# A change to a kernel

A Trainium2 kernel in raw Bass. Each change is traced through the code before it is run; then its result is given, and at the end why.

## The inputs

From the reference program:

~~~python
kernel_name = 'mk_gnn_ffn_d4_gnn_r32_7aec33'
~~~

The reference program's inputs, by name, type and shape:

~~~text
x: float32 [3125, 256]
src: int32 [53125]
dst: int32 [53125]
edge_attr_3: float32 [53125, 3]
edge_weight: float32 [53125]
L0_gnn_W_neigh: float32 [256, 256]
L0_gnn_W_self: float32 [256, 256]
L0_gnn_b_self: float32 [256]
L0_ffn_attention_mask: float32 [8, 1, 1, 128]
L0_ffn_wr: float32 [256, 1]
L0_ffn_br: float32 [1]
L0_ffn_w1: float32 [256, 1024]
L0_ffn_b1: float32 [1024]
L0_ffn_w2: float32 [1024, 256]
L0_ffn_b2: float32 [256]
L1_gnn_W: float32 [256, 256]
L1_gnn_a_src: float32 [8, 32]
L1_gnn_a_dst: float32 [8, 32]
L1_gnn_edge_W: float32 [256, 3]
L1_gnn_edge_b: float32 [256]
L1_gnn_bias: float32 [256]
L1_ffn_gate_w: float32 [256, 8]
L1_ffn_gate_b: float32 [8]
L1_ffn_w1: float32 [8, 256, 1024]
L1_ffn_b1: float32 [8, 1024]
L1_ffn_w2: float32 [8, 1024, 256]
L1_ffn_b2: float32 [8, 256]
L2_gnn_weight_l: float32 [256, 256]
L2_gnn_bias_l: float32 [256]
L2_gnn_weight_r: float32 [256, 256]
L2_gnn_bias_r: float32 [256]
L2_ffn_gamma: float32 [256]
L2_ffn_beta: float32 [256]
L2_ffn_Wr: float32 [256, 8]
L2_ffn_br: float32 [8]
L2_ffn_W1: float32 [8, 256, 512]
L2_ffn_b1: float32 [8, 512]
L2_ffn_W2: float32 [8, 512, 256]
L2_ffn_b2: float32 [8, 256]
L3_gnn_W1: float32 [256, 128]
L3_gnn_b1: float32 [128]
L3_gnn_W2: float32 [128, 256]
L3_gnn_b2: float32 [256]
L3_ffn_W1: float32 [256, 1024]
L3_ffn_b1: float32 [1024]
L3_ffn_Wg: float32 [1024, 8]
L3_ffn_bg: float32 [8]
L3_ffn_Wd: float32 [8, 1024, 256]
L3_ffn_bd: float32 [8, 256]
~~~

## The kernel

This version passes the check below. Parts that the changes do not touch are left out, as marked.

~~~python
import concourse.bass as bass
from concourse import mybir
from concourse.bass import ds
from contextlib import ExitStack
F32, I32, U32 = mybir.dt.float32, mybir.dt.int32, mybir.dt.uint32
ALU, ACT, AX = mybir.AluOpType, mybir.ActivationFunctionType, mybir.AxisListType
P = 128
NODES, D = 3125, 256
EDGES = 53125
NT = 26
ROWS = NT * P
FULL = NODES // P
REST = NODES - FULL * P
ET = 416
U = 16
H = U // 2
Q = 4
# ... lines 18 to 25 left out
TC = ET // 4
# ... lines 27 to 29 left out
def tensors(nc, g, stack):
    def sb(name, shape, dt=F32):
        return stack.enter_context(nc.sbuf_tensor(g.tag + name, shape, dt))
# ... lines 33 to 37 left out
    g.srcc = sb("src_cols", [P, ET + H], I32)
    g.dstc = sb("dst_cols", [P, ET], I32)
    g.local = sb("dst_local", [P, ET + 8])
    g.window = sb("dst_window", [1, ET], I32)
    g.ident = sb("identity", [P, P])
    g.iota = sb("iota_row", [P, 2 * P])
    g.ones = sb("ones", [P, P])
# ... lines 45 to 49 left out
    g.first_dst = sb("first_dst", [TC, 4])
    g.cell, g.repeats = sb("count_cell", [P, ET], I32), sb("repeats", [P, ET], BF16)
    g.counts = nc.dram_tensor("edge_counts", (SRC * CELLS, 1), BF16).ap()
    g.counts_in = [nc.alloc_semaphore(f"counts_in{k}") for k in range(2)]
    g.share_cell, g.shares = sb("share_cell", [P, ET], I32), sb("shares", [P, ET])
    g.weights = nc.dram_tensor("edge_weights", (CELLS * SRC, 1), F32).ap()
    g.weights_in = [nc.alloc_semaphore(f"weights_in{k}") for k in range(2)]
    g.ps = [stack.enter_context(nc.psum_tensor(f"bank{b}", [P, 512], F32)) for b in range(8)]
def load_graph(nc, g, a):
    with ExitStack() as stack:
        sem = lambda n: nc.alloc_semaphore(g.tag + n)
        x_cleared, x_loaded, idx_loaded = sem("x_cleared"), sem("x_loaded"), sem("idx_loaded")
        consts, ident0, win = sem("consts"), sem("ident_cleared"), sem("win_ready")
        win_sum, step = sem("win_sum"), sem("window_step")
        wi = stack.enter_context(nc.sbuf_tensor(g.tag + "window_tile", [1, ET], I32))
# ... lines 65 to 85 left out
        def _(dve):
            nc.vector.memset(g.x[:, FULL:NT, :], 0.0).then_inc(x_cleared, 1)
            nc.vector.memset(g.ones[:, :], 1.0).then_inc(consts, 1)
# ... lines 89 to 92 left out
            nc.vector.tensor_scalar(wi[:, :], g.dstc[0:1, :], 7, None, ALU.logical_shift_right).then_inc(step, 1)
# ... lines 94 to 100 left out
        def _(pe):
            pe.wait_ge(win, 1)
            pe.wait_ge(consts, 7)
            nc.tensor.matmul(g.ps[0][:, 0:ET], g.ones[0:1, :], df[0:1, :], start=True, stop=True).then_inc(win_sum, 1)
# ... lines 105 to 118 left out
def layer_norm(nc, g, table, meanwhile=None):
    with ExitStack() as stack:
        sem = lambda n: nc.alloc_semaphore(g.tag + n)
        stat, aggr, root, inv, shifted, normed, scaled, stored = (sem("ln_" + n) for n in ("stat", "aggr", "root", "inv", "shifted", "normed", "scaled", "stored"))
# ... lines 123 to 163 left out
        def _(sp):
# ... lines 165 to 170 left out
            sp.dma_start(table.rearrange("(t p) d -> p t d", p=P), g.xn[:, :, :]).then_inc(stored, 16)
            sp.wait_ge(stored, 16)
def copy_indices(nc, g, act, i, idx, copied, used):
    for h in range(2):
        act.wait_ge(used, U * i + (h + 1) * H)
        nc.scalar.activation(idx[:, h * H:(h + 1) * H], g.srcc[:, ds(U * i + h * H, H)], ACT.Copy).then_inc(copied, 1)
def copy_next_indices(nc, g, act, i, h, idx, copied, used):
    act.wait_ge(used, U * i + (h + 2) * H)
    nc.scalar.activation(idx[:, (1 - h) * H:(2 - h) * H], g.srcc[:, ds(U * i + (h + 1) * H, H)], ACT.Copy).then_inc(copied, 1)
def gather_sources(nc, g, pool, table, rows, idx, copied, used, claimed, gathered):
    with nc.gpsimd.Fori(0, ET // U) as i:
        for u in range(U):
            if u % H == 0:
                pool.wait_ge(copied, 2 * i + u // H + 1)
            pool.wait_ge(used, U * i + u + 1)
            pool.sem_inc(claimed, 1)
            nc.gpsimd.indirect_dma_start(rows[:, u, :], None, table,
                                         bass.IndirectOffsetOnAxis(ap=idx[:, u:u + 1].bitcast(U32), axis=0)).then_inc(gathered[u], 16)
def turn_sums(nc, g, name, chunks, den_t=None, den=None):
    with ExitStack() as stack:
        turned, back = nc.alloc_semaphore(g.tag + name + "_turned"), [nc.alloc_semaphore(g.tag + name + f"_back{k}") for k in range(2)]
# ... lines 192 to 221 left out
def project(nc, g, name, weights, bias, width, stage, finish, chunks=2, meanwhile=None):
    K = len(weights)
    with ExitStack() as stack:
        sem = lambda n: nc.alloc_semaphore(g.tag + name + n)
        staged = [sem(f"_staged{k}") for k in range(K)]
        turned, lhs_ready, product, used = sem("_turned"), sem("_lhs_ready"), sem("_product"), sem("_used")
        rows = stack.enter_context(nc.sbuf_tensor(g.tag + name + "_rows", [P, 2, K, chunks * P], F32))
        lhs = stack.enter_context(nc.sbuf_tensor(g.tag + name + "_lhs", [P, 2, K * chunks * P], F32))
        block = stack.enter_context(nc.Block(g.tag + name))
        def staging(eng, who, t, s):
            for k in range(K):
                if stage[k][0] == who:
                    eng.wait_ge(turned, t + 1)
                    stage[k][1](rows[:, s, k, :], t).then_inc(staged[k], 1)
# ... lines 236 to 246 left out
        def _(pe):
            pe.sem_inc(turned, 2)
            pe.sem_inc(product, 2)
            def turn(i):
                for s in range(2):
                    t = 2 * i + s
                    pe.wait_ge(lhs_ready, t + 1)
                    for k in range(K):
                        pe.wait_ge(staged[k], t + 1)
                        for c in range(chunks):
                            last = nc.tensor.transpose(g.ps[s][:, (chunks * k + c) * P:(chunks * k + c + 1) * P],
                                                       rows[:, s, k, c * P:(c + 1) * P], g.ident[:, :])
                    last.then_inc(turned, 1)
            def multiply(i):
                for s in range(2):
                    t = 2 * i + s
                    pe.wait_ge(lhs_ready, t + 3)
                    pe.wait_ge(used, t + 1)
                    if bias is not None:
                        nc.tensor.matmul(g.ps[2 + s][:, 0:width], g.ones[0:1, :], bias, start=True, stop=False)
# ... lines 267 to 288 left out
        def _(dve):
            dve.sem_inc(used, 2)
# ... lines 291 to 293 left out
            def finish_pair(i):
                for s in range(2):
                    t = 2 * i + s
                    dve.wait_ge(product, t + 3)
                    finish(dve, g.ps[2 + s][:, 0:width], t, s).then_inc(used, 1)
# ... lines 299 to 303 left out
def load_weights(nc, g, name, pairs):
    with ExitStack() as stack:
        loaded = nc.alloc_semaphore(g.tag + name + "_loaded")
# ... lines 307 to 312 left out
def loads(nc, g, name, pairs):
    loaded = nc.alloc_semaphore(g.tag + name + "_loaded")
    def run(sp):
        for dst, src in pairs:
            sp.dma_start(dst, src).then_inc(loaded, 16)
        sp.wait_ge(loaded, 16 * len(pairs))
    return run
def rows_in(w, c=P):
    return w.rearrange("(c p) n -> p c n", p=c)
def across(v):
    return v.rearrange("(o n) -> o n", o=1).to_broadcast([P, v.shape[0]])
def layer0_gnn(nc, g, a, table):
    with ExitStack() as stack:
        sb = lambda n, s: stack.enter_context(nc.sbuf_tensor(g.tag + n, s, F32))
        w_self, w_neigh, b_self, inv = sb("w_self", [P, 2, D]), sb("w_neigh", [P, 2, D]), sb("b_self", [1, D]), sb("inv_deg", [P, NT])
        layer_norm(nc, g, table, loads(nc, g, "l0g", [(w_self[:, :, :], rows_in(a.l0g_w_self_t)), (w_neigh[:, :, :], rows_in(a.l0g_w_neigh_t)),
                                                      (b_self[:, :], a.l0g_b_self)]))
        layer0_sums(nc, g, a, table, w_self, b_self, inv)
# ... lines 331 to 354 stand in the diff
        high_i = sb("high_i", [P, ET], I32)
# ... lines 356 to 376 stand in the diff
            for to, of in clears[NG0:]:
                sp.dma_start(to, of).then_inc(zeroed, 16)
            sp.wait_ge(zeroed, 16 * len(clears))
        @block.gpsimd
        def _(pool):
            nc.gpsimd.iota(own[:, :], [[1, ET]], base=NODES, channel_multiplier=0, allow_small_or_imprecise_dtypes=True).then_inc(numbered, 1)
            for t in range(ET):
                if t >= U:
                    pool.wait_ge(summed, t - U + 1)
                nc.gpsimd.indirect_dma_start(rows[:, t % U, :], None, table,
                                             bass.IndirectOffsetOnAxis(ap=g.srcc[:, t:t + 1].bitcast(U32), axis=0)).then_inc(gathered[t % U], 16)
# ... lines 388 to 394 stand in the diff
                    t = c * G0 + k
                    at = 4 * (t % (2 * G0))
# ... lines 397 to 402 stand in the diff
                for c in range(2):
                    last = nc.tensor.transpose(g.ps[5][:, c * P:(c + 1) * P], g.xn[:, n, c * P:(c + 1) * P], g.ident[:, :])
                last.then_inc(turned, 1)
            def own_product(n):
                pe.wait_ge(lifted, n + 1)
                if n >= 1:
                    pe.wait_ge(used, n)
                nc.tensor.matmul(g.ps[7][:, 0:D], g.ones[0:1, :], b_self[0:1, :], start=True, stop=False)
                for c in range(2):
                    last = nc.tensor.matmul(g.ps[7][:, 0:D], xnt[:, c, n * P:(n + 1) * P], w_self[:, c, :], start=False, stop=(c == 1))
                last.then_inc(product, 1)
            pe.wait_ge(step, 4)
            nc.tensor.matmul(g.ps[7][:, 0:ET], pick_last[:, :], dstf[:, :], start=True, stop=True).then_inc(last_seen, 1)
            pe.wait_ge(step, 9)
            for t in range(ET):
                if t % SELF == 5 and t // SELF < NT:
                    turn(t // SELF)
                if t % SELF == 13 and t // SELF < NT:
# ... lines 421 to 432 stand in the diff
        def _(act):
            act.wait_ge(negated, 1)
            for t in range(ET):
                if t >= 2:
                    act.wait_ge(hot, t - 1)
                nc.scalar.activation(dist[:, t % 2, :], g.iota[:, 0:P], ACT.Abs, bias=minus_local[:, t:t + 1]).then_inc(far, 1)
                if t >= 4:
                    act.wait_ge(summed, t - 3)
                act.wait_ge(far, t + 1)
                nc.scalar.activation(onehot[:, t % 4, :], dist[:, t % 2, :], ACT.Relu, bias=g.ones[:, 0:1], scale=-1.0).then_inc(hot, 1)
                if t % SELF == 10 and t // SELF < NT:
                    n = t // SELF
                    act.wait_ge(turned, n + 1)
                    nc.scalar.activation(xnt[:, :, n * P:(n + 1) * P], g.ps[5][:, 0:D].rearrange("p (c n) -> p c n", c=2), ACT.Copy).then_inc(lifted, 1)
        @block.vector
        def _(dve):
            base = [nc.vector.alloc_register(g.tag + f"sum_base{u}") for u in range(G0)]
            nc.vector.tensor_scalar(minus_local[:, :], g.local[:, 0:ET], -1.0, None, ALU.mult).then_inc(negated, 1)
            nc.vector.memset(addends[:, :, 0:1], 1.0).then_inc(step, 1)
# ... lines 452 to 462 stand in the diff
            nc.vector.tensor_copy(g.first_dst[:, :], ri[:, 1, :].rearrange("k (c n) -> k c n", c=4)[:, :, 0]).then_inc(step, 1)
            nc.vector.memset(low[:, 0:1], 0.0).then_inc(step, 1)
            dve.wait_ge(step, 7)
            nc.vector.scalar_tensor_tensor(out=key[:, :], in0=dstf[:, :], scalar=4096.0, in1=srcf[:, :], op0=ALU.mult, op1=ALU.add).then_inc(step, 1)
            dve.wait_ge(last_seen, 1)
            nc.vector.tensor_tensor(low[:, 1:ET], dstf[:, 1:ET], g.ps[7][:, 0:ET - 1], ALU.is_equal).then_inc(step, 1)
            dve.wait_ge(numbered, 1)
            nc.vector.tensor_tensor(own[:, :], own[:, :], dstf[:, :], ALU.subtract).then_inc(step, 1)
            dve.wait_ge(step, 10)
            nc.vector.tensor_tensor(own[:, :], own[:, :], low[:, :], ALU.mult).then_inc(step, 1)
            nc.vector.tensor_copy(high[:, :], high_i[:, :]).then_inc(step, 1)
            dve.wait_ge(step, 12)
            nc.vector.tensor_tensor(own[:, :], own[:, :], dstf[:, :], ALU.add).then_inc(step, 1)
            nc.vector.scalar_tensor_tensor(out=low[:, :], in0=high[:, :], scalar=-float(P), in1=dstf[:, :], op0=ALU.mult, op1=ALU.add).then_inc(step, 1)
            dve.wait_ge(step, 14)
            nc.vector.scalar_tensor_tensor(out=low_cell[:, :], in0=srcf[:, :], scalar=float(CELLS), in1=own[:, :], op0=ALU.mult, op1=ALU.add).then_inc(step, 1)
            dve.wait_ge(step, 15)
            nc.vector.scalar_tensor_tensor(out=own[:, :], in0=own[:, :], scalar=float(SRC), in1=srcf[:, :], op0=ALU.mult, op1=ALU.add).then_inc(step, 1)
            dve.wait_ge(step, 16)
            nc.vector.tensor_copy(g.cell[:, :], low_cell[:, :]).then_inc(step, 1)
            nc.vector.tensor_copy(g.share_cell[:, :], own[:, :]).then_inc(step, 1)
            dve.wait_ge(weights_in, 16)
            part = lambda k: addends[:, :, k:k + 1].rearrange("p t o -> p (t o)")
            nc.vector.tensor_copy(part(1), edge_w[:, :]).then_inc(step, 1)
            dve.wait_ge(step, 19)
            nc.vector.tensor_tensor(left[:, :], edge_w[:, :], part(1), ALU.subtract).then_inc(step, 1)
            dve.wait_ge(step, 20)
            nc.vector.tensor_copy(part(2), left[:, :]).then_inc(step, 1)
            dve.wait_ge(step, 21)
            nc.vector.tensor_tensor(part(3), left[:, :], part(2), ALU.subtract).then_inc(step, 1)
            dve.wait_ge(step, 22)
            dve.wait_ge(cleared, 2)
# ... lines 495 to 504 stand in the diff
                else:
                    nc.vector.tensor_tensor(high_hot[:, s, :, :], g.iota[:, 0:NT].unsqueeze(1).to_broadcast([P, G0, NT]),
                                            cols(high).to_broadcast([P, G0, NT]), ALU.is_equal).then_inc(matched, 1)
            def share(c):
                dve.wait_ge(counted, c + 1)
                at, cols = 4 * G0 * (c % 2), slice(c * G0, (c + 1) * G0)
                sums = g.ps[4][:, at:at + 4 * G0].rearrange("p (t k) -> p t k", k=4)
                nc.vector.tensor_reduce(g.shares[:, cols], sums[:, :, 1:4], AX.X, ALU.add).then_inc(shared, 1)
                nc.vector.scalar_tensor_tensor(out=g.repeats[:, cols].unsqueeze(2), in0=dstf[:, cols].unsqueeze(2), scalar=float(NODES), in1=sums[:, :, 0:1],
                                               op0=ALU.is_lt, op1=ALU.mult).then_inc(shared, 1)
# ... lines 515 to 522 stand in the diff
                    n = t // SELF
                    dve.wait_ge(product, n + 1)
                    nc.vector.tensor_tensor(g.x[:, n, :], g.x[:, n, :], g.ps[7][:, 0:D], ALU.add).then_inc(used, 1)
                b = nc.vector.snap(base[t % G0], min_val=0, max_val=ROWS - P)
                dve.wait_ge(summed, t + 1)
# ... lines 528 to 534 stand in the diff
            nc.vector.tensor_scalar(inv[:, :], g.deg[:, :], 1.0, None, ALU.max).then_inc(done, 1)
            dve.wait_ge(done, 2)
            nc.vector.reciprocal(inv[:, :], inv[:, :]).then_inc(done, 1)
            dve.wait_ge(done, 3)
            dve.wait_ge(shared, 2 * NG0)
def layer0_neighbours(nc, g, w_neigh, inv):
    with ExitStack() as stack:
        product, added = nc.alloc_semaphore(g.tag + "nb_product"), nc.alloc_semaphore(g.tag + "nb_added")
        block = stack.enter_context(nc.Block(g.tag + "neighbours"))
        @block.tensor
        def _(pe):
            for t in range(NT):
                if t >= 8:
                    pe.wait_ge(added, t - 7)
                for c in range(2):
# ... lines 550 to 552 left out
        def _(dve):
            for t in range(NT):
                dve.wait_ge(product, t + 1)
                nc.vector.scalar_tensor_tensor(out=g.x[:, t, :], in0=g.ps[t % 8][:, 0:D], scalar=inv[:, t:t + 1], in1=g.x[:, t, :],
                                               op0=ALU.mult, op1=ALU.add).then_inc(added, 1)
            dve.wait_ge(added, NT)
def turn_nodes(nc, g, xnt):
    with ExitStack() as stack:
        turned, placed = nc.alloc_semaphore(g.tag + "turn_turned"), [nc.alloc_semaphore(g.tag + f"turn_placed{k}") for k in range(2)]
        block = stack.enter_context(nc.Block(g.tag + "turn_nodes"))
        placing = lambda t: (xnt[:, :, t * P:(t + 1) * P], g.ps[t % 4][:, 0:D].rearrange("p (c n) -> p c n", c=2))
# ... lines 564 to 585 left out
def layer0_ffn(nc, g, a, table):
    scratch = nc.dram_tensor("score_scratch", (ROWS,), F32).ap()
    with ExitStack() as stack:
        sb = lambda n, s: stack.enter_context(nc.sbuf_tensor(g.tag + n, s, F32))
        wr, br = sb("wr_rows", [P, D]), sb("br", [P, 1])
        w1, b1, w2, b2 = sb("l0_w1", [P, 2, H0]), sb("l0_b1", [P, H0 // P]), sb("l0_w2", [P, H0 // P, D]), sb("l0_b2", [1, D])
        scores, gate, srow, xnt = sb("scores", [P, NT]), sb("gate", [P, NT]), sb("score_row", [P, ROWS]), g.acct
        layer_norm(nc, g, None, loads(nc, g, "l0f", [(wr[:, :], across(a.l0f_wr)), (br[:, :], across(a.l0f_br)), (w1[:, :, :], rows_in(a.l0f_w1)),
                                 (b1[:, :], a.l0f_b1_cols), (w2[:, :, :], rows_in(a.l0f_w2)), (b2[:, :], a.l0f_b2)]))
        turn_nodes(nc, g, xnt)
        G = 2 * P
        NF = H0 // P
        with ExitStack() as s2:
            sem = lambda n: nc.alloc_semaphore(g.tag + "mod_" + n)
            ranked, selected, hidden, active, summed, used, passed = (sem(n) for n in
                ("ranked", "selected", "hidden", "active", "summed", "used", "passed"))
            above, ahead, same = (s2.enter_context(nc.sbuf_tensor(g.tag + n, [P, NT], F32)) for n in ("above", "ahead", "same"))
            junk = s2.enter_context(nc.sbuf_tensor(g.tag + "rank_junk", [P, 3, ROWS], F32))
            before = s2.enter_context(nc.sbuf_tensor(g.tag + "before", [P, P], F32))
            dot, scored, turned_scores, copied, stored, across_in = (sem(n) for n in ("dot", "scored", "turned_scores", "scores_copied", "scores_stored", "scores_across"))
            prod, score_rows = (s2.enter_context(nc.sbuf_tensor(g.tag + n, s, F32)) for n, s in (("router_prod", [P, 4, D]), ("score_rows", [NT, P])))
            ht = s2.enter_context(nc.sbuf_tensor(g.tag + "hidden_t", [P, NF, G], F32))
            block = s2.enter_context(nc.Block(g.tag + "mod_ffn"))
            @block.gpsimd
            def _(pool):
                nc.gpsimd.affine_select(out=before[:, :], in_=g.ones[:, :], compare_op=ALU.is_gt, fill=0.0, base=0,
# ... lines 612 to 616 left out
            def _(sp):
                sp.wait_ge(copied, 1)
                sp.dma_start(scratch.rearrange("(t p) -> t p", p=P), score_rows[:, :]).then_inc(stored, 16)
                sp.wait_ge(stored, 16)
                sp.dma_start(srow[:, :], across(scratch)).then_inc(across_in, 16)
            @block.tensor
            def _(pe):
# ... lines 624 to 626 left out
                for i in range(0, ROWS // G):
                    for f in range(NF):
                        pe.wait_ge(active, NF * i + f + 1)
                        for c in range(2):
                            last = nc.tensor.matmul(g.ps[f % 4][:, 0:G], w1[:, c, f * P:(f + 1) * P],
                                                    xnt[:, c, ds(i * G, G)], start=(c == 0), stop=(c == 1))
                        last.then_inc(hidden, 1)
                    for s in range(2):
                        pe.wait_ge(used, 2 * i + s + 1)
                        nc.tensor.matmul(g.ps[4 + s][:, 0:D], g.ones[0:1, :], b2[0:1, :], start=True, stop=False)
# ... lines 637 to 641 left out
                        last.then_inc(summed, 1)
            @block.scalar
            def _(act):
                act.sem_inc(active, 4)
                act.sem_inc(summed, 2)
                act.sem_inc(used, 2)
                for i in range(0, ROWS // G):
                    for f in range(NF):
                        act.wait_ge(hidden, NF * i + f + 5)
                        if f == 0:
                            act.wait_ge(summed, 2 * i + 2)
                        nc.scalar.activation(ht[:, f, :], g.ps[f % 4][:, 0:G], ACT.Gelu_apprx_tanh,
                                             bias=b1[:, f:f + 1]).then_inc(active, 1)
                    for s in range(2):
                        act.wait_ge(summed, 2 * i + s + 3)
                        nc.scalar.activation(g.acc[:, ds(2 * i + s, 1), :], g.ps[4 + s][:, 0:D], ACT.Copy).then_inc(used, 1)
            @block.vector
            def _(dve):
# ... lines 660 to 671 left out
                for t in range(FULL + 1):
# ... lines 673 to 684 left out
                    nc.vector.scalar_tensor_tensor(out=junk[:, 2, 0:w], in0=srow[:, t * P:t * P + w], scalar=scores[:, t:t + 1],
                                                   in1=before[:, 0:w], op0=ALU.is_equal, op1=ALU.mult,
                                                   accum_out=same[:, t:t + 1]).then_inc(ranked, 1)
                    n += 1
                for to in (above, ahead, same):
# ... lines 690 to 694 left out
                nc.vector.tensor_tensor(above[:, :], above[:, :], same[:, :], ALU.add).then_inc(selected, 1)
# ... lines 696 to 700 left out
                dve.wait_ge(used, NT + 2)
# ... lines 702 to 704 left out
HEADS, HD = 8, 32
# ... lines 706 to 711 left out
def layer1_gnn(nc, g, a, table):
    htable = nc.dram_tensor("gat_rows", (ROWS, HEADS + D), F32).ap()
    kept = nc.dram_tensor("kept_rows", (ET // Q, P, Q, D), F32).ap()
    with ExitStack() as stack:
        sb = lambda n, s, d=F32: stack.enter_context(nc.sbuf_tensor(g.tag + n, s, d))
        alpha, bias = sb("alpha", [P, ET, HEADS]), sb("bias", [P, D])
        dst = g.acc[:, :, :].rearrange("p t d -> p (t d)")[:, 0:CE + 2].bitcast(I32)
# ... lines 719 to 721 left out
def gat_features(nc, g, a, htable, kept, alpha, dst_chunks, bias):
    with ExitStack() as stack:
        sb = lambda n, s, d=F32: stack.enter_context(nc.sbuf_tensor(g.tag + n, s, d))
# ... lines 725 to 727 left out
        layer_norm(nc, g, None, loads(nc, g, "gat", [(wt[:, :, HEADS:HEADS + D], rows_in(a.l1g_w_t)), (w[:, :, :], rows_in(a.l1g_w)),
                                    (acol[:, 0:2], a.l1g_a_src_cols), (acol[:, 2:4], a.l1g_a_dst_cols),
                                    (edge_w[0:3, :], a.l1g_edge_w_t), (edge_w[3:4, :], a.l1g_edge_b), (bias[:, :], across(a.l1g_bias))]))
        with ExitStack() as s2:
            sem = lambda n: nc.alloc_semaphore(g.tag + n)
            spread, masked, folded, placed = sem("a_spread"), sem("a_masked"), sem("a_folded"), sem("a_placed")
            block = s2.enter_context(nc.Block(g.tag + "fold_scores"))
            @block.vector
            def _(dve):
                for c in range(2):
                    for k in range(2):
                        nc.vector.tensor_scalar(blockd[:, c, k * HEADS:(k + 1) * HEADS], g.ones[:, 0:HEADS],
                                                acol[:, 2 * k + c:2 * k + c + 1], None, ALU.mult).then_inc(spread, 1)
# ... lines 741 to 746 left out
            def _(pool):
                pool.wait_ge(spread, 4)
# ... lines 749 to 768 left out
        with ExitStack() as s2:
            stored = nc.alloc_semaphore(g.tag + "h_stored")
            block = s2.enter_context(nc.Block(g.tag + "store_h"))
            @block.sync
            def _(sp):
                sp.dma_start(htable.rearrange("(t p) d -> p t d", p=P), hs[:, :, 0:HEADS + D]).then_inc(stored, 16)
                sp.wait_ge(stored, 16)
        attr_parts = split_encoding(nc, g, a, edge_w, w_rows)
        edge_scores(nc, g, hs, a, attr_parts, w_rows, htable, kept, alpha, dst_chunks)
def split_encoding(nc, g, a, edge_w, w_rows):
    parts = nc.dram_tensor("attr_parts", (3, 3 * ET * P), BF16).ap()
    w_parts = nc.dram_tensor("edge_w_parts", (3, 4, D), BF16).ap()
    with ExitStack() as stack:
        sb = lambda n, s, d=F32: stack.enter_context(nc.sbuf_tensor(g.tag + "x_" + n, s, d))
        step, loaded, stored, placed = (nc.alloc_semaphore(g.tag + "x_" + n) for n in ("step", "loaded", "stored", "placed"))
# ... lines 784 to 788 left out
        def _(sp):
            sp.dma_start(attr[:, :], a.edge_attr_flat).then_inc(loaded, 16)
            sp.wait_ge(step, 10)
            sp.dma_start(w_parts.rearrange("j k d -> k j d"), w_split[:, :, :]).then_inc(stored, 16)
            sp.dma_start(parts.rearrange("i (p n) -> p i n", p=P), split[:, :, :]).then_inc(stored, 16)
            sp.wait_ge(stored, 32)
# ... lines 795 to 816 left out
def edge_scores(nc, g, hs, a, attr_parts, w_rows, htable, kept, alpha, dst_chunks):
    with ExitStack() as stack:
        sem = lambda n: nc.alloc_semaphore(g.tag + "s_" + n)
# ... lines 820 to 822 left out
        hot, looked, encoded, relued, based, mixed, reduced = (sem(n) for n in (
            "hot", "looked_up", "encoded", "relued", "based", "mixed", "reduced"))
        sb = lambda n, s, d=F32: stack.enter_context(nc.sbuf_tensor(g.tag + "s_" + n, s, d))
        rows = sb("rows", [P, U, HEADS + D])
        dst, onehot_t = sb("dst_across", [P, PARTS, Q * P], I32), sb("onehot_t", [P, 4, 2, P])
# ... lines 828 to 840 left out
        def _(sp):
            by_part = attr_parts.rearrange("i (k n) -> (i k) n", k=3)
            def keep(k):
                sp.wait_ge(based, U + Q * (k + 1))
                q = k % PARTS
                sp.dma_start(kept[k], rows[:, q * Q:(q + 1) * Q, HEADS:HEADS + D]).then_inc(put[q], 16)
            sp.wait_ge(ones_set, 1)
            for k in range(ET // Q):
# ... lines 849 to 851 left out
                sp.dma_start(dst[:, q, :], a.dst_row[k * (Q * P) + 1:(k + 1) * (Q * P) + 1]
                             .rearrange("(o n) -> o n", o=1).to_broadcast([P, Q * P])).then_inc(attrs[q], 16)
# ... lines 854 to 942 left out
def edge_softmax(nc, g, alpha, dst):
# ... lines 944 to 946 left out
    with ExitStack() as stack:
        sem = lambda n: nc.alloc_semaphore(g.tag + "m_" + n)
        sb = lambda n, s, d=F32: stack.enter_context(nc.sbuf_tensor(g.tag + n, s, d))
        turned, placed, step, diff, ends, wide, expd, shared, back, home = (sem(n) for n in (
            "turned", "placed", "step", "diff", "ends", "wide", "exp", "shared", "back", "home"))
# ... lines 952 to 955 left out
        dist, same, before = sb("dist", [P, P], I32), sb("same_head", [P, P], I32), sb("chunk_mask", [P, 2, P])
# ... lines 957 to 1002 left out
        def _(dve):
# ... lines 1004 to 1035 left out
            at = lambda r: g.ps[5][:, r * P:(r + 1) * P]
# ... lines 1037 to 1068 left out
            for k, (q, m) in enumerate(groups):
                cols = slice(q * P, (q + m) * P)
# ... lines 1071 to 1076 left out
RG = 6
def weighted_sum(nc, g, kept, weight, bias):
    with ExitStack() as stack:
        sem = lambda n: nc.alloc_semaphore(g.tag + "w_" + n)
        sb = lambda n, s, d=F32: stack.enter_context(nc.sbuf_tensor(g.tag + "w_" + n, s, d))
        loaded = [sem(f"loaded{k}") for k in range(RG)]
        weighed, summed, added, cleared, negated, far, hot, blank, zeroed, biased, turned, raised = (sem(n) for n in (
            "weighed", "summed", "added", "cleared", "negated", "far", "hot", "blank", "counts_zeroed", "biased", "turned", "raised"))
        rows, part = sb("rows", [P, RG, Q, D]), sb("part", [P, 4, D])
        onehot, dist, minus_local = sb("onehot", [P, 4, P]), sb("dist", [P, 2, P]), sb("minus_local", [P, ET])
# ... lines 1087 to 1170 left out
def route(nc, g, name, logits, picks, capacity, slots, r, clear, meanwhile=None):
    with ExitStack() as stack:
        sem = lambda n: nc.alloc_semaphore(g.tag + name + n)
        sb = lambda n, s, d=F32: stack.enter_context(nc.sbuf_tensor(g.tag + name + n, s, d))
        step, masks, counted, shifted, expd, zeroed, zero = (sem(n) for n in (
# ... lines 1176 to 1298 left out
    sb = lambda n, s, d=F32: stack.enter_context(nc.sbuf_tensor(g.tag + name + n, s, d))
    r.weight, r.read, r.write = sb("_weight", [P, picks, NT]), sb("_read", [P, picks, NT], I32), sb("_write", [P, picks, NT], I32)
    r.expert, r.spare, r.rows = sb("_expert", [1, rows // P], I32), rows, rows
# ... lines 1302 to 1322 left out
def collect_rows(nc, g, name, r, picks, out, guard=False):
    S, G = 8, 4
    with ExitStack() as stack:
        sem = lambda n: nc.alloc_semaphore(g.tag + name + n)
        back = [sem(f"_back{s}") for s in range(S)]
        used = sem("_used")
        rows = stack.enter_context(nc.sbuf_tensor(g.tag + name + "_back_rows", [P, S, D], F32))
# ... lines 1330 to 1381 left out
def layer1_ffn(nc, g, a, table):
    with ExitStack() as stack:
        sb = lambda n, s, d=F32: stack.enter_context(nc.sbuf_tensor(g.tag + n, s, d))
# ... lines 1385 to 1391 left out
        NF, NR = H1 // P, SLOTS // P
        with ExitStack() as s2:
            sem = lambda n: nc.alloc_semaphore(g.tag + "e_" + n)
            sb2 = lambda n, s: s2.enter_context(nc.sbuf_tensor(g.tag + "e_" + n, s, F32))
            loaded = [sem(f"loaded{s}") for s in range(2)]
            stored = [sem(f"stored{s}") for s in range(2)]
# ... lines 1398 to 1401 left out
            rows, xt, ht, y = sb2("rows", [P, 2, NR, D]), sb2("xt", [P, 2, SLOTS]), sb2("ht", [P, NF, SLOTS]), sb2("y", [P, 2, NR, D])
# ... lines 1403 to 1510 left out
        sem = lambda n: nc.alloc_semaphore(g.tag + "again_" + n)
# ... lines 1512 to 1548 left out
def layer2_ffn(nc, g, a, table):
    with ExitStack() as stack:
        sb = lambda n, s, d=F32: stack.enter_context(nc.sbuf_tensor(g.tag + n, s, d))
# ... lines 1552 to 1559 left out
        with ExitStack() as s2:
            sb2 = lambda n, s: s2.enter_context(nc.sbuf_tensor(g.tag + n, s, F32))
# ... lines 1562 to 1569 left out
        with ExitStack() as s2:
            sem = lambda n: nc.alloc_semaphore(g.tag + "e_" + n)
            IN, OUT = 8, 4
            loaded = [sem(f"loaded{s}") for s in range(IN)]
            stored = [sem(f"stored{s}") for s in range(OUT)]
            turned, xt_ready, hidden, biased, active, turned_h, ht_ready, product, copied = (sem(n) for n in (
                "turned", "xt_ready", "hidden", "biased", "active", "turned_h", "ht_ready", "product", "copied"))
            part = lambda k, lo, m, n: g.acct[:, k, lo:lo + m * n].rearrange("p (s n) -> p s n", s=m)
            rows, xt, h, ht, y = part(0, 0, IN, D), part(0, IN * D, 2, D), part(1, 0, 2, H2), part(1, 2 * H2, 2, H2), part(1, 4 * H2, OUT, D)
# ... lines 1579 to 1700 left out
def layer3_ffn(nc, g, a, table):
    NF = H3 // P
    with ExitStack() as stack:
        sb = lambda n, s, d=F32: stack.enter_context(nc.sbuf_tensor(g.tag + n, s, d))
        r = new_route(nc, g, stack, "top", 1, T3 * P)
        w1, b1, wd, bd = sb("w1", [P, 2, H3]), sb("b1", [P, NF]), sb("wd", [P, NF, E * D]), g.acc[:, :, :].rearrange("p t d -> p (t d)")[:, 0:E * D]
        with ExitStack() as s1:
# ... lines 1708 to 1711 left out
            with ExitStack() as s2:
                sem = lambda n: nc.alloc_semaphore(g.tag + "g_" + n)
                xnt = g.acct
                ht = s2.enter_context(nc.sbuf_tensor(g.tag + "g_ht", [P, NF, 2 * P], F32))
                turn_nodes(nc, g, xnt)
                hidden, active, product, used = sem("hidden"), sem("active"), sem("product"), sem("used")
# ... lines 1718 to 1762 left out
        with ExitStack() as s2:
            sem = lambda n: nc.alloc_semaphore(g.tag + "e_" + n)
            sb2 = lambda n, s: s2.enter_context(nc.sbuf_tensor(g.tag + "e_" + n, s, F32))
            stored = [sem(f"stored{s}") for s in range(2)]
            loaded, turned, xt_ready, hidden, active, product, copied, freed = (sem(n) for n in (
                "loaded", "turned", "xt_ready", "hidden", "active", "product", "copied", "freed"))
            rows, xt, ht, y = sb2("rows", [P, 2, D]), sb2("xt", [P, 2, 2 * P]), sb2("ht", [P, NF, 2 * P]), sb2("y", [P, 2, D])
# ... lines 1770 to 1850 left out
def weighted_products(nc, g, a, table, bias):
    S, half, w = 6, SRC // 2, SRC // 8
    whole = NODES // P
    with ExitStack() as stack:
        sem = lambda n: nc.alloc_semaphore(g.tag + "b_" + n)
        sb = lambda n, s, d=F32: stack.enter_context(nc.sbuf_tensor(g.tag + "b_" + n, s, d))
        loaded = [sem(f"loaded{k}") for k in range(S)]
        stored, listed, fetched, used, done, lifted, numbered, biased = (sem(n) for n in (
# ... lines 1859 to 1892 left out
        def _(pe):
            for i, (h, s) in enumerate(order):
# ... lines 1895 to 1897 left out
                for c in range(2):
                    rows = g.xn[:, s, c * P:(c + 1) * P] if s < whole else extra[:, s - whole, c * P:(c + 1) * P]
# ... lines 1900 to 1907 left out
        def _(act):
            for h in range(2):
                for b in range(8):
# ... lines 1911 to 1914 left out
                    at = h * half + b % 4 * w
# ... lines 1916 to 1922 left out
def layer2_sums(nc, g, wl, wr):
    with ExitStack() as stack:
        turned, placed, product, added = (nc.alloc_semaphore(g.tag + "o_" + n) for n in ("turned", "placed", "product", "added"))
        xnt = stack.enter_context(nc.sbuf_tensor(g.tag + "o_xnt", [P, 4, 2, P], F32))
# ... lines 1927 to 1965 left out
        sb = lambda n, s: stack.enter_context(nc.sbuf_tensor(g.tag + n, s, F32))
# ... lines 1967 to 1972 left out
def split_rows(nc, g, name, rows, parts):
    with ExitStack() as stack:
        cut, left = nc.alloc_semaphore(g.tag + name + "_cut"), nc.alloc_semaphore(g.tag + name + "_left")
# ... lines 1976 to 1978 left out
        at = lambda k, c: parts[:, k, c * n:(c + 1) * n]
# ... lines 1980 to 1995 left out
def count_products(nc, g, name, parts, owners, out, own=None, ready=None, before=None, beside=None):
    S = 5
    with ExitStack() as stack:
        sem = lambda n: nc.alloc_semaphore(g.tag + name + n)
        sb = lambda n, s, d=F32: stack.enter_context(nc.sbuf_tensor(g.tag + name + n, s, d))
        loaded = [sem(f"_loaded{k}") for k in range(S)]
        used, lifted, turned, cut, left, done, out_ready = (sem(n) for n in (
# ... lines 2003 to 2078 left out
def hidden_rows(nc, g, out, hs, dinv2, shift):
    with ExitStack() as stack:
        sem = lambda n: nc.alloc_semaphore(g.tag + "mid_" + n)
        turned, added, scaled, shifted, relued = (sem(n) for n in ("turned", "added", "scaled", "shifted", "relued"))
# ... lines 2083 to 2109 left out
def layer3_gnn(nc, g, a, table):
    with ExitStack() as stack:
        sb = lambda n, s, d=F32: stack.enter_context(nc.sbuf_tensor(g.tag + n, s, d))
# ... lines 2113 to 2116 left out
        sums = g.acc[:, :, :].rearrange("p t d -> p (t d)")
        out, shift = sums[:, 0:SRC], sums[:, ROWS:ROWS + SRC]
        layer_norm(nc, g, None, loads(nc, g, "l3g", [(w1[:, :, :], rows_in(a.l3g_w1)), (w2[:, :], a.l3g_w2), (b1[:, :], across(a.l3g_b1)), (b2[:, :], a.l3g_b2.to_broadcast([P, D]))]))
        with ExitStack() as s2:
            step, rooted, listed = nc.alloc_semaphore(g.tag + "dinv_step"), nc.alloc_semaphore(g.tag + "dinv_rooted"), nc.alloc_semaphore(g.tag + "dinv_listed")
# ... lines 2122 to 2141 left out
        ready, biased = nc.alloc_semaphore(g.tag + "owners_ready"), nc.alloc_semaphore(g.tag + "biased")
# ... lines 2143 to 2156 left out
        with ExitStack() as s2:
            product, placed = nc.alloc_semaphore(g.tag + "end_product"), nc.alloc_semaphore(g.tag + "end_placed")
# ... lines 2159 to 2172 left out
def store_out(nc, g, src, out):
    with ExitStack() as stack:
        stored = nc.alloc_semaphore("out_stored")
# ... lines 2176 to 2195 left out
def _layout(inputs):
# ... lines 2197 to 2201 left out
    cols = lambda u: n(row(u).reshape(ET, P).T)
# ... lines 2203 to 2241 left out
~~~

## The check

Each version is built for the chip and then run in the instruction-level simulator with its race detector on. The run must end, and the outputs must be finite and agree with the reference within bounds. A version can fail by a data race, a semaphore race, a deadlock, NaN or inf, wrong values, a read of memory that it has not written, or a refusal by the build. The simulator fills memory that was never written with NaN and refuses most reads of bytes that still belong to an earlier tile.

## Change 1, to the kernel above

~~~diff
--- before.py
+++ after.py
@@ -331,24 +331,26 @@
         layer0_neighbours(nc, g, w_neigh, inv)
 G0 = 8
 NG0 = ET // G0
+KEYS = 4
 def layer0_sums(nc, g, a, table, w_self, b_self, inv):
-    key_rows = nc.dram_tensor("key_rows", (ET * P,), F32).ap()
+    key_bytes = nc.dram_tensor("key_bytes", (3, ET * P), BF16).ap()
     with ExitStack() as stack:
         sem = lambda n: nc.alloc_semaphore(g.tag + "sum_" + n)
         sb = lambda n, s, d=F32: stack.enter_context(nc.sbuf_tensor(g.tag + "sum_" + n, s, d))
         gathered = [sem(f"gathered{u}") for u in range(U)]
-        spread = [sem(f"spread{k}") for k in range(2)]
+        key_in = [sem(f"key_in{k}") for k in range(2)]
         zeroed, weights_in, shared = sem("weights_zeroed"), sem("weights_in"), sem("shared")
-        cleared, negated, far, hot, summed, added, rows_in_, row_key, stored, step, numbered, last_seen = (sem(n) for n in (
-            "cleared", "negated", "far", "hot", "tile_summed", "tile_added", "rows_in", "row_key", "stored", "step", "numbered", "last_seen"))
+        cleared, negated, far, hot, summed, added, rows_in_, row_key, stored, step, numbered, last_seen, lined, spread, ones_cast = (sem(n) for n in (
+            "cleared", "negated", "far", "hot", "tile_summed", "tile_added", "rows_in", "row_key", "stored", "step", "numbered", "last_seen", "lined", "spread", "ones_cast"))
         matched, counted, turned, lifted, product, used, done = (sem(n) for n in (
             "matched", "counted", "turned", "lifted", "product", "used", "done"))
         zeros = sb("zeros", [P, SRC // 2])
         edge_w, left, addends = sb("edge_w", [P, ET]), sb("edge_w_left", [P, ET]), sb("addends", [P, ET, 4], BF16)
         rows, onehot, dist = sb("rows", [P, U, D]), sb("onehot", [P, 4, P]), sb("dist", [P, 2, P])
         minus_local = sb("minus_local", [P, ET])
-        ri, rf = sb("rows_i", [TC, 2, 4 * P], I32), sb("rows_f", [TC, 2, 4 * P])
-        across_key, same = sb("across_key", [P, 2, G0, P]), sb("same", [P, 2, G0, P], BF16)
+        ri, byte = sb("rows_i", [TC, 4, 4 * P], I32), sb("row_bytes", [TC, 3, 4 * P], BF16)
+        key_line, ones3 = sb("key_line", [3, 2, KEYS * G0 * P], BF16), sb("ones3", [3, P], BF16)
+        same = sb("same", [P, 2, G0, P], BF16)
         low_hot, high_hot = sb("low_hot", [P, 2, G0, P], BF16), sb("high_hot", [P, 2, G0, NT], BF16)
         pick_last = sb("pick_last", [P, P])
         srcf, dstf, key, own, low, low_cell, high = (sb(n, [P, ET]) for n in ("srcf", "dstf", "key", "own", "low", "low_cell", "high"))
@@ -356,21 +358,27 @@
         xnt = g.acc[:, :, :].rearrange("p t d -> p (t d)").rearrange("p (c n) -> p c n", c=2)
         block = stack.enter_context(nc.Block(g.tag + "sum_edges"))
         SELF = 16
+        sums = lambda t: g.ps[t % 4 // 2][:, t % 2 * D:(t % 2 + 1) * D]
         @block.sync
         def _(sp):
             sp.dma_start(ri[:, 0, :], a.src_row.rearrange("(k n) -> k n", n=4 * P)).then_inc(rows_in_, 16)
             sp.dma_start(edge_w[:, :], a.edge_weight_cols).then_inc(weights_in, 16)
             sp.dma_start(ri[:, 1, :], a.dst_row[1:1 + ET * P].rearrange("(k n) -> k n", n=4 * P)).then_inc(rows_in_, 16)
-            sp.wait_ge(row_key, 3)
-            sp.dma_start(key_rows.rearrange("(k n) -> k n", n=4 * P), rf[:, 1, :]).then_inc(stored, 16)
-            sp.wait_ge(stored, 16)
+            sp.wait_ge(row_key, 7)
+            for k in range(3):
+                sp.dma_start(key_bytes[k, :].rearrange("(k n) -> k n", n=4 * P), byte[:, k, :]).then_inc(stored, 16)
+            sp.wait_ge(stored, 48)
             half = SRC // 2
             by_row = g.weights.rearrange("(r n) o -> r (n o)", n=SRC)
             clears = [(by_row[k * P:(k + 1) * P, h * half:(h + 1) * half], zeros[:, :]) for k in range(WT) for h in range(2)]
             for c in range(NG0):
+                if c % KEYS == 0:
+                    k = c // KEYS
+                    if k >= 2:
+                        sp.wait_ge(spread, 2 * KEYS * (k - 1))
+                    sp.dma_start(key_line[:, k % 2, :], key_bytes[:, c * G0 * P:(c + KEYS) * G0 * P]).then_inc(key_in[k % 2], 16)
                 if c >= 2:
-                    sp.wait_ge(matched, 3 * (c - 1))
-                sp.dma_start(across_key[:, c % 2, :, :].rearrange("p t n -> p (t n)"), across(key_rows[c * G0 * P:(c + 1) * G0 * P])).then_inc(spread[c % 2], 16)
+                    sp.wait_ge(counted, c - 1)
                 if c == 0:
                     sp.wait_ge(cleared, 2)
                 sp.dma_start(*clears[c]).then_inc(zeroed, 16)
@@ -388,7 +396,7 @@
         @block.tensor
         def _(pe):
             def count(c):
-                pe.wait_ge(matched, 3 * (c + 1))
+                pe.wait_ge(matched, 4 * (c + 1))
                 if c >= 2:
                     pe.wait_ge(shared, 2 * (c - 1))
                 for k in range(G0):
@@ -397,6 +405,16 @@
                     nc.tensor.matmul(g.ps[4][:, at:at + 4], same[:, c % 2, k, :], addends[:, t, :], start=True, stop=True)
                     last = nc.tensor.matmul(g.ps[6][:, 0:NT], low_hot[:, c % 2, k, :], high_hot[:, c % 2, k, :], start=(t == 0), stop=(t == ET - 1))
                 last.then_inc(counted, 1)
+            def spread_keys(c, h):
+                k = c // KEYS
+                if c == 0 and h == 0:
+                    pe.wait_ge(ones_cast, 1)
+                if c % KEYS == 0 and h == 0:
+                    pe.wait_ge(key_in[k % 2], 16 * (k // 2 + 1))
+                if c >= 1:
+                    pe.wait_ge(matched, 4 * (c - 1) + h + 1)
+                at = (c % KEYS * 2 + h) * 4 * P
+                nc.tensor.matmul(g.ps[2 + h][:, :], ones3[0:3, :], key_line[0:3, k % 2, at:at + 4 * P], start=True, stop=True).then_inc(spread, 1)
             def turn(n):
                 if n >= 1:
                     pe.wait_ge(lifted, n)
@@ -421,12 +439,14 @@
                     own_product(t // SELF)
                 if t % G0 == 2 and t > G0:
                     count(t // G0 - 1)
+                if t % G0 in (0, 2):
+                    spread_keys(t // G0, t % G0 // 2)
                 pe.wait_ge(hot, t + 1)
                 if t >= 4:
                     pe.wait_ge(added, t - 3)
                 pe.wait_ge(gathered[t % U], 16 * (t // U + 1))
                 for c in range(2):
-                    last = nc.tensor.matmul(g.ps[t % 4][:, c * P:(c + 1) * P], rows[:, t % U, c * P:(c + 1) * P], onehot[:, t % 4, :], start=True, stop=True)
+                    last = nc.tensor.matmul(sums(t)[:, c * P:(c + 1) * P], rows[:, t % U, c * P:(c + 1) * P], onehot[:, t % 4, :], start=True, stop=True)
                 last.then_inc(summed, 1)
             count(NG0 - 1)
         @block.scalar
@@ -452,11 +472,19 @@
             nc.vector.tensor_copy(pick_last[:, :], g.ident[:, P - 1:P].to_broadcast([P, P])).then_inc(step, 1)
             nc.vector.tensor_copy(srcf[:, :], g.srcc[:, 0:ET]).then_inc(step, 1)
             nc.vector.tensor_copy(dstf[:, :], g.dstc[:, :]).then_inc(step, 1)
+            nc.vector.memset(ones3[:, :], 1.0).then_inc(ones_cast, 1)
             dve.wait_ge(rows_in_, 32)
-            for k in range(2):
-                nc.vector.tensor_copy(rf[:, k, :], ri[:, k, :]).then_inc(row_key, 1)
+            nc.vector.tensor_scalar(ri[:, 2, :], ri[:, 1, :], 4, None, ALU.logical_shift_right).then_inc(row_key, 1)
+            nc.vector.tensor_scalar(ri[:, 3, :], ri[:, 1, :], 15, 4, ALU.bitwise_and, ALU.logical_shift_left).then_inc(row_key, 1)
             dve.wait_ge(row_key, 2)
-            nc.vector.scalar_tensor_tensor(out=rf[:, 1, :], in0=rf[:, 1, :], scalar=4096.0, in1=rf[:, 0, :], op0=ALU.mult, op1=ALU.add).then_inc(row_key, 1)
+            nc.vector.tensor_scalar(byte[:, 0, :], ri[:, 2, :], 65536.0, None, ALU.mult).then_inc(row_key, 1)
+            nc.vector.tensor_scalar(ri[:, 2, :], ri[:, 0, :], 8, None, ALU.logical_shift_right).then_inc(row_key, 1)
+            dve.wait_ge(row_key, 4)
+            nc.vector.tensor_tensor(ri[:, 3, :], ri[:, 3, :], ri[:, 2, :], ALU.add).then_inc(row_key, 1)
+            nc.vector.tensor_scalar(ri[:, 2, :], ri[:, 0, :], 255, None, ALU.bitwise_and).then_inc(row_key, 1)
+            dve.wait_ge(row_key, 6)
+            nc.vector.tensor_scalar(byte[:, 1, :], ri[:, 3, :], 256.0, None, ALU.mult)
+            nc.vector.tensor_copy(byte[:, 2, :], ri[:, 2, :]).then_inc(row_key, 1)
             nc.vector.memset(zeros[:, :], 0.0).then_inc(cleared, 1)
             nc.vector.memset(g.acct[:, :, :], 0.0).then_inc(cleared, 1)
             nc.vector.tensor_scalar(high_i[:, :], g.dstc[:, :], 7, None, ALU.logical_shift_right).then_inc(step, 1)
@@ -495,10 +523,12 @@
             def match(c, part):
                 s, cols = c % 2, lambda v: v[:, c * G0:(c + 1) * G0].unsqueeze(2)
                 if part == 0:
-                    dve.wait_ge(spread[s], 16 * (c // 2 + 1))
                     if c >= 2:
                         dve.wait_ge(counted, c - 1)
-                    nc.vector.tensor_tensor(same[:, s, :, :], across_key[:, s, :, :], cols(key).to_broadcast([P, G0, P]), ALU.is_equal).then_inc(matched, 1)
+                    for h in range(2):
+                        dve.wait_ge(spread, 2 * c + h + 1)
+                        nc.vector.tensor_tensor(same[:, s, 4 * h:4 * h + 4, :], g.ps[2 + h][:, :].rearrange("p (t n) -> p t n", n=P),
+                                                key[:, c * G0 + 4 * h:c * G0 + 4 * h + 4].unsqueeze(2).to_broadcast([P, 4, P]), ALU.is_equal).then_inc(matched, 1)
                 elif part == 1:
                     nc.vector.tensor_tensor(low_hot[:, s, :, :], g.iota[:, 0:P].unsqueeze(1).to_broadcast([P, G0, P]),
                                             cols(low).to_broadcast([P, G0, P]), ALU.is_equal).then_inc(matched, 1)
@@ -515,8 +545,8 @@
             for t in range(ET):
                 if t % G0 == 0:
                     nc.vector.reg_load(base, g.dstc[0:1, t:t + G0])
-                if t % G0 in (1, 4, 6):
-                    match(t // G0, (1, 4, 6).index(t % G0))
+                if t % G0 in (3, 4, 6):
+                    match(t // G0, (3, 4, 6).index(t % G0))
                 if t % G0 == 3 and t > G0:
                     share(t // G0 - 1)
                 if t % SELF == 15 and t // SELF < NT:
@@ -528,7 +558,7 @@
                 if t:
                     dve.wait_ge(added, t)
                 nc.vector.tensor_tensor(g.acct[:, :, ds(b, P)], g.acct[:, :, ds(b, P)],
-                                        g.ps[t % 4][:, 0:D].rearrange("p (c n) -> p c n", c=2), ALU.add).then_inc(added, 1)
+                                        sums(t).rearrange("p (c n) -> p c n", c=2), ALU.add).then_inc(added, 1)
             share(NG0 - 1)
             nc.vector.tensor_copy(g.deg[:, :], g.ps[6][:, 0:NT]).then_inc(done, 1)
             dve.wait_ge(done, 1)
~~~

### Trace

1. Hunks in order.
 - Names: `key_rows` becomes `key_bytes` (3, 53248) in bf16. The semaphores `spread[k]` become `key_in[k]`, with a single `spread` and `ones_cast` added. `rf` and `across_key` go; `byte`, `key_line` and `ones3` arrive, and `ri` grows to four planes.
 - Sync queue: three byte stores, 13 loads of `key_line`, and the clears are paced by `counted`. A lambda `sums` maps tiles to PSUM banks 0 and 1.
 - Tensor: `count` waits on 4 per group, `spread_keys` writes banks 2 and 3, and tile products go through `sums(t)`.
 - Vector: byte arithmetic on `ri`, `match` part 0 in two halves from banks 2 and 3 and moved to t%8 == 3, and the add reads `sums(t)`.

2. Is the key still the same number? Vector's key is dst*4096+src. The planes are (dst>>4)*65536, ((dst&15)*16 + (src>>8))*256 and src&255. Their sum is dst*4096+src. With dst at most 3199, dst>>4 is at most 199. With src below 4096, the middle byte is at most 255. Each plane is an 8-bit integer times a power of two, so bf16 holds it exactly. Three products with 1.0 sum in fp32 below 2^24. Values are exact.

3. Operands: `ones3[0:3]` [3,128] and `key_line[0:3, s, at:at+512]` are both bf16 from partition 0. The output is [128,512] fp32, one full bank. The slice start is at = (c%4*2+h)*512, last 3584, ending at 4096, which equals KEYS*G0*P. `nc.vector.tensor_scalar(ri[:, 3, :], ri[:, 1, :], 15, 4, ALU.bitwise_and, ALU.logical_shift_left)` uses bit operations in both places, on int32. Legal as far as is printed.

4. Line loads: c = 0, 4, ..., 48 give k = 0..12, and 52 groups divide evenly. At k=2 (c=8) sync waits `spread` >= 8, which is groups 0..3, exactly slot 0's users. At k=12 it waits 88, groups 0..43; slot 0 was last used by k=10, groups 40..43. `key_in[k % 2]` is waited at 16*(k//2+1), and the next load on that semaphore follows the consumers. No mixed increments.

5. Can the new sync pacing stall? Before the k=2 load, the trip at c=7 needs counted >= 6. `count(5)` runs at t=50, and `spread_keys(8,0)` is only at t=64. For k=12, counted >= 46 arrives at t=370, and the need is at t=384. It moves.

6. The matched counts: part 0 gives 2, and parts 1 and 2 give 1 each. `spread_keys(1,0)` waits 1 and (1,1) waits 2, the two reads of group 0. At c=51 it waits 201 and 202, correct. Vector at t=8c+3 waits spread 2c+1 and 2c+2. Tensor issues them at t=8c and 8c+2, which need adds only up to 8c-2. `count(c-1)` at t=8c+2 needs matched 4c, which is finished at vector trip 8c-2. `count(51)` after the loop needs 208, done at t=414. No cycle.

7. Bank 4: does `count(c)` write it while `share(c-1)` reads? `count(c)` is at tensor t=8c+10, and the previous trip waited added >= 8c+6. `share(c-1)` stands ahead of those adds on vector's FIFO. Closed by `pe.wait_ge(added, t - 3)`.

8. Now banks 0 and 1. `sums = lambda t: g.ps[t % 4 // 2][:, t % 2 * D:(t % 2 + 1) * D]` gives t=0 bank 0 columns 0..255, t=1 bank 0 columns 256..511, t=2 and t=3 bank 1, and t=4 bank 0 again. Before the change, `g.ps[t % 4]` gave every live tile its own bank. What orders vector's read of tile 0 against tensor's write of tile 1? The read starts on `dve.wait_ge(summed, t + 1)`, value 1. The write of tile 1 waits `hot` >= 2 and `gathered[1]` >= 16, and `added` only from t=4, as t-3. Neither wait names the add of tile 0. At t=4 the wait is added >= 1, so tile 0's reader is done but tile 1's add, reading the same bank, need not be. At t=101 (bank 0, upper half) the wait is added >= 98, while the add of tile 100 in the lower half is free to run.

9. Do disjoint columns save it? All 128 partitions are touched by both, so every quadrant is shared. The Trainium skill's PSUM page says a TensorE write and a VectorE read on one bank and quadrant collide even at disjoint columns, raise an error, and mostly give the reader wrong data. It says to guard by bank, not by address. Does the scalar engine hold tensor back? Onehot t needs only summed >= t-3 and hot/far steps, so it can run ahead. The overlap is reachable on nearly every pair of tiles. The has_written clear by start=True does no harm, since each product is a single matmul and data is kept.

10. Byte planes: `nc.vector.tensor_scalar(byte[:, 1, :], ri[:, 3, :], 256.0, None, ALU.mult)` has no increment, and sync reads that plane after row_key 7, which the next instruction raises. VectorE's queue is strict FIFO, so this probably holds; a detector demanding an increment per write would call it a race as well. The rewrites of `ri[:, 2, :]` behind its readers rest on the same order. The reads after writes wait at 2, 4 and 6.

11. `ones3` is written by vector and waited through `ones_cast`. The stores reach DRAM before loads through `sp.wait_ge(stored, 48)`.

12. Space per partition: removed 4096 + 8192; added 4096 (`ri`) + 3072 + 16384 + 256, so growth is 11520 bytes. Printed or inferable tensors of this phase come to roughly 211 thousand bytes against about 208 KiB, but SRC and several persistent tensors are left out. The total cannot be formed, and a refusal remains possible.

13. Weighing: values, counts and slots hold. The fault followed to its end is two tiles per PSUM bank with tensor writing one half while vector reads the other, met from tiles 0 and 1 on. A space refusal would come earlier but is not shown. The forecast is a PSUM bank conflict reported as a data race, with some doubt whether the check judges by bank or by bytes.

Verdict before the run: it fails with a data race (chance of passing: 32 in 100).

### Result

The version failed with a data race.

~~~text
RaceCondition: Single-core race (core 0)
WRITE(layer0_gnn_sum_rows_i) without proper synchronization with prior op READ(layer0_gnn_sum_rows_i) which is DVE instruction #84, but this WRITE is only synchronized with DVE instructions through #83.
Prior Instruction I-7598 : DVE TensorScalarPtr wait:S[layer0_gnn_sum_row_key]>=2 out=[dt.bfloat16@layer0_gnn_sum_row_bytes_set:[[1536, 104], [1, 512]]] in=[dt.int32@layer0_gnn_sum_rows_i_set+1024:[[2048, 104], [1, 512]], 65536] op0=AluOpType.mult reverse0=False op1=AluOpType.bypass reverse1=False apply_transpose=False is_tensor_scalar_addr=False is_scalar_tensor_tensor=False is_tensor_tensor_scan=False negate_second_output=False  update:S[layer0_gnn_sum_row_key]++1
Current Instruction I-7599 : DVE TensorScalarPtr out=[dt.int32@layer0_gnn_sum_rows_i_set+1024:[[2048, 104], [1, 512]]] in=[dt.int32@layer0_gnn_sum_rows_i_set:[[2048, 104], [1, 512]], 8] op0=AluOpType.logical_shift_right reverse0=False op1=AluOpType.bypass reverse1=False apply_transpose=False is_tensor_scalar_addr=False is_scalar_tensor_tensor=False is_tensor_tensor_scan=False negate_second_output=False  update:S[layer0_gnn_sum_row_key]++1
~~~

## Trying a fix

Step 10 names it: I-7599 rewrites `ri[:, 2, :]` while I-7598 (DVE #84) reads it, ordered only through #83. Before I-7599 the repair must supply `row_key` 3; the 255 rewrite likewise needs 5. Plane 1 gets its own increment here, so sync waits for 8.

~~~diff
--- before.py
+++ after.py
@@ -365,5 +365,5 @@
             sp.dma_start(edge_w[:, :], a.edge_weight_cols).then_inc(weights_in, 16)
             sp.dma_start(ri[:, 1, :], a.dst_row[1:1 + ET * P].rearrange("(k n) -> k n", n=4 * P)).then_inc(rows_in_, 16)
-            sp.wait_ge(row_key, 7)
+            sp.wait_ge(row_key, 8)
             for k in range(3):
                 sp.dma_start(key_bytes[k, :].rearrange("(k n) -> k n", n=4 * P), byte[:, k, :]).then_inc(stored, 16)
@@ -479,10 +479,12 @@
             dve.wait_ge(row_key, 2)
             nc.vector.tensor_scalar(byte[:, 0, :], ri[:, 2, :], 65536.0, None, ALU.mult).then_inc(row_key, 1)
+            dve.wait_ge(row_key, 3)
             nc.vector.tensor_scalar(ri[:, 2, :], ri[:, 0, :], 8, None, ALU.logical_shift_right).then_inc(row_key, 1)
             dve.wait_ge(row_key, 4)
             nc.vector.tensor_tensor(ri[:, 3, :], ri[:, 3, :], ri[:, 2, :], ALU.add).then_inc(row_key, 1)
+            dve.wait_ge(row_key, 5)
             nc.vector.tensor_scalar(ri[:, 2, :], ri[:, 0, :], 255, None, ALU.bitwise_and).then_inc(row_key, 1)
             dve.wait_ge(row_key, 6)
-            nc.vector.tensor_scalar(byte[:, 1, :], ri[:, 3, :], 256.0, None, ALU.mult)
+            nc.vector.tensor_scalar(byte[:, 1, :], ri[:, 3, :], 256.0, None, ALU.mult).then_inc(row_key, 1)
             nc.vector.tensor_copy(byte[:, 2, :], ri[:, 2, :]).then_inc(row_key, 1)
             nc.vector.memset(zeros[:, :], 0.0).then_inc(cleared, 1)
~~~

Each rewrite of `ri[:, 2, :]` now follows its reader. All eight vector instructions of the chain raise `row_key`, so 8 covers the three byte planes and each wait is met by earlier instructions. No space is added, and the build already got past the allocator. The remaining doubt is the pair of tiles that `sums` puts into one PSUM bank: their bytes are disjoint and reused only after `added`, but a check by bank would refuse them. Chance of passing: 80 in 100.

The patched version failed with a data race.

~~~text
PsumBankConflict: PSUM bank conflict (core 0): DVE READ(bank0) and the earlier PE WRITE(bank0) both use PSUM bank 0, partitions 0-31, and nothing orders them: the earlier instruction is PE instruction #7 and engine DVE is only synchronized with PE instructions through #5. Two engines may not access one 2048-byte PSUM bank within the same 32-partition quadrant at the same time, reads included and whether or not their bytes overlap (here partitions 0-127 on PE and 0-127 on DVE): the bank is one single-ported RAM per partition and the hardware does not arbitrate. On trn2 the NEFF runs to completion and NRT reports TRAINIUM_NC_ERROR_TYPE_PSUM_COLLISION (NRT_EXEC_COMPLETED_WITH_ERR, code 1004), a colliding read can return corrupted data and a colliding Activation or DVE write is mostly dropped; measured for every pairing of a PE write, an Activation read or write and a DVE read or write in one block, clean across quadrants and across banks. Order the two with a semaphore wait, or put them on different banks. (neuron-cc's scheduler fences such pairs, in a pass concourse does not run; Tile 
~~~

### A second try, on top of the first

The first fault is gone; the bank conflict of step 8, which it hid, now shows. The message, cut at its end, names a DVE read and the earlier PE instruction #7's write, both in bank 0 across partitions 0-127, with DVE synchronized only through #5. The change's `sums` puts tiles 0 and 1 into the two halves of that bank. DVE reads tile 0 once `summed` is 1, while PE may write tile 1, since `added` is first waited for at t=4. Consecutive tiles need different banks, and a bank's next write must follow its last read. Banks 0 and 1 are the ones left for tiles, so the repair alternates them and makes tile t wait for `added` t-1, which covers tile t-2. A wait alone would have to serialize each pair.

~~~diff
--- before.py
+++ after.py
@@ -359,5 +359,5 @@
         block = stack.enter_context(nc.Block(g.tag + "sum_edges"))
         SELF = 16
-        sums = lambda t: g.ps[t % 4 // 2][:, t % 2 * D:(t % 2 + 1) * D]
+        sums = lambda t: g.ps[t % 2][:, 0:D]
         @block.sync
         def _(sp):
@@ -443,6 +443,6 @@
                     spread_keys(t // G0, t % G0 // 2)
                 pe.wait_ge(hot, t + 1)
-                if t >= 4:
-                    pe.wait_ge(added, t - 3)
+                if t >= 2:
+                    pe.wait_ge(added, t - 1)
                 pe.wait_ge(gathered[t % U], 16 * (t // U + 1))
                 for c in range(2):
~~~

Tile t+1 now writes the other bank, and tile t+2 waits until DVE has added tile t. The tighter wait could form a cycle, but the spread for vector trip 8c+3 is issued at tensor trip 8c+2, whose earlier trips need only `added` 8c. The counts come there too, and the own product of vector trip 15 comes at tensor trip 13. Banks 2 and 3 follow `matched`; bank 4 stays ordered through `added`. A fault in a left-out line is the remaining risk. Chance of passing: 89 in 100.

The patched version passed the check.

The run confirms that, with the waits and increments of the first try kept, alternating banks and `added` t-1 pass the check; the patched version was not run on a chip. The patch cures both faults. It gives up part of the overlap: two tile products can be outstanding where the change allowed four. No run tested the wait for 5 or the increment of plane 1 alone.

## Why change 1 failed

Two rules decide the case. The first comes from the race message: for the checker, the Vector engine's program order does not order a write after a read. Before the change nothing rested on it here: the two planes of `rf` were filled once, and the later in-place write waited for both.

The second comes from the bank message and the Trainium skill's PSUM page: accesses of two engines to one bank and quadrant must be ordered, disjoint columns included. Before the change `g.ps[t % 4]` gave each of four tiles its own bank, and `added` t-3 ordered a bank's next write after its last read.

On a chip the bank conflict is a real collision. Harm from the rewrite of plane 2 is unsettled. The skill's VectorE page measures stale data for a same-engine read-after-write. It draws the next operation after the last input is consumed, yet also says an operation that is not held starts earlier.

The trace in hindsight. The forecast was right, and its cause was a real fault, but not the one reported first. Step 10 touched that one and let it go: "The rewrites of `ri[:, 2, :]` behind its readers rest on the same order", with "this probably holds". The first message rejects that order. Steps 8 and 9 found the second fault, which showed once the first was mended, and step 13 was right that it is "met from tiles 0 and 1 on". Its doubt whether the check judges by bank or by bytes is settled: by bank and quadrant. The unincremented byte plane of step 10 was named by no run; the patched version gives it an increment. Step 12 rested on left-out tensors; the runs settle that the build accepted the space.

To carry over. When a scratch plane is reused within a chain on one engine, check for each rewrite that a wait covers the completion of its last reader, as well as checking the reads after writes; this checker does not accept Vector queue order for it. When tiles are packed into fewer PSUM banks, check the waits between engines by bank and quadrant as well as by column.
